# A change to a kernel

A Trainium2 kernel in Tile for eight cores. Each change is traced through the code before it is run; then its result is given, and at the end why.

## The inputs

From the reference program:

~~~python
kernel_name = 'mk_cond_seq_d1_seqx_r4_e9ce3f'
~~~

The reference program's inputs, by name, type and shape, before any split over the cores:

~~~text
x: bfloat16 [2, 1024, 288]
cond_1152: bfloat16 [2, 288]
L0_cond_w_adaln: bfloat16 [288, 1728]
L0_cond_b_adaln: bfloat16 [1728]
L0_cond_w_qkv: bfloat16 [288, 864]
L0_cond_b_qkv: bfloat16 [864]
L0_cond_w_proj: bfloat16 [288, 288]
L0_cond_b_proj: bfloat16 [288]
L0_cond_w_gate: bfloat16 [288, 4]
L0_cond_w1: bfloat16 [4, 288, 1152]
L0_cond_b1: bfloat16 [4, 1152]
L0_cond_w2: bfloat16 [4, 1152, 288]
L0_cond_b2: bfloat16 [4, 288]
~~~

## The kernel

This version passes the check below.

~~~python
from concourse import bass, mybir
F32 = mybir.dt.float32
F16 = mybir.dt.float16
BF16 = mybir.dt.bfloat16
I32 = mybir.dt.int32
U32 = mybir.dt.uint32
ACT = mybir.ActivationFunctionType
OP = mybir.AluOpType
ENG = mybir.EngineType
C = 288
KT = 3
KR = 96
NH = 16
HD = 18
NE = 4
HID = 1152
HT = 9
SHIFT = 40.0
LMIN = 1e29
LMAX = 1e30
SM = HD ** -0.5
GRP = ((0, 6), (6, 6), (12, 4))
GOF = {h: (g, h - h0) for g, (h0, n) in enumerate(GRP) for h in range(h0, h0 + n)}
def input_shard_spec():
    return {"x": ("core_a", ("core_b", "hbm"), None), "cond_1152": ("core_a", None)}
def kernel(tc, ins, outs):
    nc = tc.nc
    out = outs[0]
    x, cond = ins["x"], ins["cond_1152"]
    w_ad, b_ad = ins["L0_cond_w_adaln"], ins["L0_cond_b_adaln"]
    w_qkv, b_qkv = ins["L0_cond_w_qkv"], ins["L0_cond_b_qkv"]
    w_pr, b_pr = ins["L0_cond_w_proj"], ins["L0_cond_b_proj"]
    w_gt = ins["L0_cond_w_gate"]
    w1, b1 = ins["L0_cond_w1"], ins["L0_cond_b1"]
    w2, b2 = ins["L0_cond_w2"], ins["L0_cond_b2"]
    def row(ap1d):
        return ap1d.rearrange("(o n) -> o n", o=1)
    def kr(t):
        return 97 if t == 0 else 96
    with (
        tc.sbuf_pool(name="cst", bufs=1) as cst,
        tc.sbuf_pool(name="wk", bufs=2) as wk,
        tc.sbuf_pool(name="pp", bufs=9) as pp,
        tc.psum_pool(name="ps", bufs=2) as ps,
        tc.manual_schedule(engines={ENG.PE, ENG.Activation, ENG.DVE, ENG.Pool, ENG.SP}),
    ):
        def work(name="w"):
            return ps.tile([128, 512], F32, name=name, tag="w", bufs=2)
        xs = cst.tile([128, 2, C], BF16, name="xs")
        nc.sync.dma_start(out=xs[:], in_=x.rearrange("o (p i) c -> p (o i) c", p=128))
        ccol = cst.tile([96, KT], BF16, name="ccol")
        nc.scalar.dma_start(out=ccol[:], in_=cond.rearrange("o (t k) -> k (o t)", k=96))
        wad = cst.tile([97, KT, 6 * C], BF16, name="wad")
        wadv = w_ad.rearrange("(t k) n -> k t n", k=KR)
        nc.sync.dma_start(out=wad[0:96, :, 0 : 2 * C], in_=wadv[:, :, 0 : 2 * C])
        nc.sync.dma_start(out=wad[96:97, 0, :], in_=row(b_ad))
        wq = cst.tile([97, KT, 3 * C], BF16, name="wq")
        nc.sync.dma_start(out=wq[0:96], in_=w_qkv.rearrange("(t k) n -> k t n", k=KR))
        nc.sync.dma_start(out=wq[96:97, 0, :], in_=row(b_qkv))
        nc.sync.dma_start(out=wad[0:96, :, 2 * C : 6 * C], in_=wadv[:, :, 2 * C : 6 * C])
        wp = cst.tile([97, KT, C], BF16, name="wp")
        nc.sync.dma_start(out=wp[0:96], in_=w_pr.rearrange("(t k) n -> k t n", k=KR))
        nc.sync.dma_start(out=wp[96:97, 0, :], in_=row(b_pr))
        wg = cst.tile([96, KT, NE], BF16, name="wg")
        nc.sync.dma_start(out=wg[:], in_=w_gt.rearrange("(t k) n -> k t n", k=KR))
        b2s = cst.tile([1, NE, C], BF16, name="b2s")
        nc.sync.dma_start(out=b2s[:], in_=b2.rearrange("(o e) n -> o e n", o=1))
        w1s = cst.tile([97, NE, KT, HID], BF16, name="w1s")
        w2s = [cst.tile([128, HT, C], BF16, name=f"w2_{e}") for e in range(NE)]
        warm = cst.tile([1, 1], F32, name="warm")
        nc.vector.memset(warm[:], 0.0)
        nc.scalar.activation(out=warm[:], in_=warm[:], func=ACT.Exp)
        pid = nc.vector.partition_id()
        nshift = cst.tile([128, 1], F32, name="nshift")
        nc.vector.memset(nshift[:], -SHIFT)
        ident = cst.tile([128, 128], F16, name="ident")
        nc.gpsimd.memset(ident[:], 1.0)
        nc.gpsimd.affine_select(
            out=ident[:], in_=ident[:], compare_op=OP.is_equal, fill=0.0, base=0,
            pattern=[[-1, 128]], channel_multiplier=1,
        )
        mask = cst.tile([128, 6], F16, name="mask")
        nc.gpsimd.memset(mask[:], 1.0)
        nc.gpsimd.affine_select(
            out=mask[:], in_=mask[:], compare_op=OP.is_ge, fill=0.0, base=0,
            pattern=[[-HD, 6]], channel_multiplier=1,
        )
        nc.gpsimd.affine_select(
            out=mask[:], in_=mask[:], compare_op=OP.is_ge, fill=0.0, base=HD - 1,
            pattern=[[HD, 6]], channel_multiplier=-1,
        )
        ones1 = cst.tile([1, 128], BF16, name="ones1")
        nc.vector.memset(ones1[:], 1.0)
        scol = cst.tile([97, KT, 128], F16, name="scol")
        nc.vector.memset(scol[96:97, 0, :], 1.0)
        hT = cst.tile([97, KT, 256], F16, name="hT")
        nc.vector.memset(hT[96:97, 0, :], 1.0)
        xnT = [cst.tile([97, KT, 128], F16, name=f"xnT{i}") for i in range(2)]
        aT = [cst.tile([97, KT, 128], F16, name=f"aT{i}") for i in range(2)]
        v_sb = [cst.tile([128, 2, NH, HD + 1], F16, name=f"v{j}") for j in range(4)]
        kT = [cst.tile([128, 3, 256], F16, name=f"kT{j}") for j in range(4)]
        vsend = cst.tile([128, 2, C], F16, name="vsend")
        allk = cst.tile([108, 8, 768], F16, name="allk")
        allv = cst.tile([128, 8, 2 * C], F16, name="allv")
        iota4 = cst.tile([128, NE], F32, name="iota4")
        onec = cst.tile([128, 1], F16, name="onec")
        nc.vector.memset(onec[:], 1.0)
        zz = cst.tile([128, NH * (HD + 1)], F16, name="zz")
        nc.vector.memset(zz[:], 0.0)
        def late_consts():
            for j in range(1, 4):
                nc.gpsimd.memset(kT[j][96:128], 0.0)
            for j in range(4):
                nc.gpsimd.memset(v_sb[j][:, :, :, HD : HD + 1], 1.0)
            for i in range(2):
                nc.gpsimd.memset(xnT[i][96:97, 0, :], 1.0)
                nc.gpsimd.memset(aT[i][96:97, 0, :], 1.0)
            for e in range(NE):
                nc.gpsimd.memset(iota4[:, e : e + 1], float(e))
        def late_weights():
            sink = cst.tile([1, 16], F16, name="sink")
            nc.sync.dma_start(out=sink[:], in_=allv[0:1, 0, 0:16])
            for e in range(NE):
                nc.sync.dma_start(out=w2s[e][:], in_=w2[e].rearrange("(p j) n -> p j n", p=128))
            for e in range(NE):
                nc.sync.dma_start(out=w1s[0:96, e], in_=w1[e].rearrange("(t k) n -> k t n", k=KR))
                nc.sync.dma_start(out=w1s[96:97, e, 0, :], in_=b1[e : e + 1, :])
        modc = cst.tile([96, 4, KT], F32, name="modc")
        scc = cst.tile([97, KT], F16, name="scc")
        nc.vector.memset(scc[96:97], 1.0)
        def silu():
            sth = wk.tile([96, KT], F32, name="sth")
            nc.scalar.activation(out=sth[:], in_=ccol[:], func=ACT.Tanh, scale=0.5)
            sth2 = wk.tile([96, KT], F32, name="sth2")
            nc.vector.tensor_scalar(out=sth2[:], in0=sth[:], scalar1=0.5, scalar2=0.5, op0=OP.mult, op1=OP.add)
            nc.vector.tensor_mul(out=scc[0:96], in0=sth2[:], in1=ccol[:])
        def mod_cols(parts, slot, name):
            pm = work(name)
            n = len(parts)
            for a, part in enumerate(parts):
                for ch in range(KT):
                    for t in range(KT):
                        c0 = part * C + ch * 96
                        nc.tensor.matmul(
                            pm[0:96, a * KT + ch : a * KT + ch + 1],
                            lhsT=wad[0 : kr(t), t, c0 : c0 + 96], rhs=scc[0 : kr(t), t : t + 1],
                            start=(t == 0), stop=(t == KT - 1),
                        )
            nc.vector.tensor_copy(out=modc[:, slot : slot + n], in_=pm[0:96, 0 : n * KT].rearrange("p (a t) -> p a t", a=n))
            nc.vector.tensor_scalar_add(out=modc[:, slot + 1], in0=modc[:, slot + 1], scalar1=1.0)
        half = cst.tile([128, 2], F32, name="half")
        nc.vector.memset(half[:], -0.5)
        euler = cst.tile([128, 1], F32, name="euler")
        nc.vector.memset(euler[:], 2.718281828459045)
        def rsqrt(y, v):
            nc.gpsimd.tensor_scalar(out=y, in0=v, scalar1=1e-6, scalar2=None, op0=OP.add)
            nc.gpsimd.tensor_tensor(out=y, in0=y, in1=half[:, 0 : y.shape[1]], op=OP.pow)
        def ln1():
            mvs = []
            for i in range(2):
                mv = wk.tile([128, 2], F32, name=f"mv{i}")
                st = wk.tile([128, 6], F32, name=f"st{i}", tag="st")
                nc.vector.bn_stats(out=st[:], in_=xs[:, i])
                nc.vector.bn_aggr(out=mv[:], in_=st[:])
                y = wk.tile([128, 1], F32, name=f"rs{i}")
                rsqrt(y[:], mv[:, 1:2])
                mvs.append((mv, y))
            silu()
            xh = [wk.tile([128, C], F16, name=f"xh{i}") for i in range(2)]
            for i in range(2):
                mv, y = mvs[i]
                nc.vector.tensor_scalar(out=xh[i][:], in0=xs[:, i], scalar1=mv[:, 0:1], scalar2=y[:], op0=OP.subtract, op1=OP.mult)
            mod_cols([0, 1], 0, "pm1")
            pt = [ps.tile([96, KT, 256], F16, name=f"pt{a}", tag="s", bufs=2) for a in range(2)]
            for i in range(2):
                for t in range(KT):
                    nc.tensor.transpose(pt[t // 2][:, t, i * 128 : (i + 1) * 128], xh[i][:, t * 96 : (t + 1) * 96], ident[:])
            for t in (2, 0, 1):
                o = hT[0:96, t]
                if t == 2:
                    nc.scalar.activation(out=o, in_=pt[1][:, t], func=ACT.Identity, scale=modc[:, 1, t : t + 1], bias=modc[:, 0, t : t + 1])
                else:
                    nc.vector.tensor_scalar(out=o, in0=pt[0][:, t], scalar1=modc[:, 1, t : t + 1], scalar2=modc[:, 0, t : t + 1], op0=OP.mult, op1=OP.add)
        qs = cst.tile([128, 3, 128], F16, name="qs")
        qbd = [cst.tile([128, NH, 128], F16, name=f"qbd{i}") for i in range(2)]
        def qk_mm(base, g, dst):
            c0 = base + GRP[g][0] * HD
            for t in range(KT):
                nc.tensor.matmul(dst, lhsT=wq[0 : kr(t), t, c0 : c0 + 128], rhs=hT[0 : kr(t), t], start=(t == 0), stop=(t == KT - 1))
        def q_group(g):
            n = GRP[g][1]
            pq = work(f"pq{g}")
            qk_mm(0, g, pq[:, 0:256])
            nc.vector.tensor_mul(
                out=qbd[0][:, GRP[g][0] : GRP[g][0] + n], in0=pq[:, 0:128].unsqueeze(1).broadcast_to([128, n, 128]),
                in1=mask[:, 0:n].unsqueeze(2).broadcast_to([128, n, 128]),
            )
            nc.vector.tensor_copy(out=qs[:, g], in_=pq[:, 128:256])
        def q_late(g):
            n = GRP[g][1]
            nc.vector.tensor_mul(
                out=qbd[1][:, GRP[g][0] : GRP[g][0] + n], in0=qs[:, g].unsqueeze(1).broadcast_to([128, n, 128]),
                in1=mask[:, 0:n].unsqueeze(2).broadcast_to([128, n, 128]),
            )
        pk12 = []
        def k_group(g):
            if g == 0:
                pk = work("pk0")
                qk_mm(C, 0, pk[:, 0:256])
                nc.scalar.copy(out=kT[0][:, 0], in_=pk[:, 0:256])
            elif g == 1:
                pk12.append(work("pk12"))
                qk_mm(C, 1, pk12[0][:, 0:256])
            else:
                qk_mm(C, 2, pk12[0][:, 256:512])
                nc.vector.tensor_copy(out=kT[0][:, 1:3].rearrange("p g n -> p (g n)"), in_=pk12[0][:])
        def v_tile(i):
            pv = work(f"pv{i}")
            for t in range(KT):
                nc.tensor.matmul(pv[:, 0:C], lhsT=hT[0 : kr(t), t, i * 128 : (i + 1) * 128], rhs=wq[0 : kr(t), t, 2 * C : 3 * C], start=(t == 0), stop=(t == KT - 1))
            nc.vector.tensor_copy(out=vsend[:, i], in_=pv[:, 0:C])
            nc.vector.tensor_copy(out=v_sb[0][:, i, :, 0:HD], in_=vsend[:, i].rearrange("p (h d) -> p h d", h=NH))
        def slot(j):
            return (pid // 4) * 4 + (pid + j) % 4
        def recv_k(j):
            nc.vector.tensor_copy(out=kT[j][0:108].rearrange("p g n -> p (g n)").unsqueeze(1), in_=allk[:, bass.ds(slot(j), 1)])
        def recv_v(j):
            nc.vector.tensor_copy(out=v_sb[j][:, :, :, 0:HD], in_=allv[:, bass.ds(slot(j), 1)].rearrange("p o (i h d) -> p (o i) h d", i=2, h=NH))
        gbc = cst.tile([128, 2, C], F32, name="gbc")
        wpg = cst.tile([97, KT, C], F16, name="wpg")
        def mod_rows(a, part):
            pg = work(f"pg{a}")
            for t in range(KT):
                nc.tensor.matmul(pg[:, 0:C], lhsT=scol[0 : kr(t), t], rhs=wad[0 : kr(t), t, part * C : (part + 1) * C], start=(t == 0), stop=(t == KT - 1))
            nc.vector.tensor_copy(out=gbc[:, a], in_=pg[:, 0:C])
        def scale_wp():
            for t in range(KT):
                nc.gpsimd.tensor_mul(out=wpg[0 : kr(t), t], in0=wp[0 : kr(t), t], in1=gbc[0 : kr(t), 0])
        w2g = [cst.tile([128, HT, C], F16, name=f"w2g_{e}") for e in range(NE)]
        b2g = cst.tile([1, NE, C], F16, name="b2g")
        gh = cst.tile([128, C], F16, name="gh")
        def scale_w2(eng, e, a, n=1):
            eng.tensor_mul(
                out=w2g[e][:, 3 * a : 3 * (a + n)], in0=w2s[e][:, 3 * a : 3 * (a + n)],
                in1=gh[:].unsqueeze(1).broadcast_to([128, 3 * n, C]),
            )
        def scale_b2():
            nc.vector.tensor_copy(out=gh[:], in_=gbc[:, 1])
            nc.gpsimd.tensor_mul(out=b2g[:], in0=b2s[:], in1=gh[0:1].unsqueeze(1).broadcast_to([1, NE, C]))
        def span(i, cs, gs=(0, 1, 2)):
            return [(i, h, kt) for c in cs for g in gs for kt in (2 * c, 2 * c + 1)
                    for h in range(GRP[g][0], GRP[g][0] + GRP[g][1])]
        own_b = span(1, (0,), (1, 2))
        tiles = (span(0, (0,), (0,)) + span(1, (0,), (0,)) + span(0, (0,), (1, 2)) + own_b[:4]
                 + span(0, (1, 2, 3)) + own_b[4:] + span(1, (1, 2, 3)))
        NU = len(tiles) // 8
        s_t, p_t = {}, {}
        def scores(u):
            s = ps.tile([128, 2, 4, 128], F32, name=f"s{u}", tag="s", bufs=2)
            tl = tiles[u * 8 : u * 8 + 8]
            for bk in range(2):
                b = tl[bk * 4 : bk * 4 + 4]
                a = 0
                while a < 4:
                    i, h, kt = b[a]
                    g, hl = GOF[h]
                    n = 1
                    while a + n < 4 and b[a + n][2] == kt and GOF[b[a + n][1]][0] == g and b[a + n][1] == h + n:
                        n += 1
                    nc.tensor.matmul(
                        s[:, bk, a : a + n].rearrange("p a q -> p (a q)"),
                        lhsT=kT[kt // 2][:, g, (kt % 2) * 128 : (kt % 2) * 128 + 128],
                        rhs=qbd[i][:, h : h + n].rearrange("p a q -> p (a q)"),
                        start=True, stop=True,
                    )
                    a += n
            s_t[u] = s
        def expu(u):
            p = pp.tile([128, 8, 128], BF16, name=f"p{u}", tag="p")
            nc.scalar.activation(out=p[:], in_=s_t.pop(u)[:].rearrange("p b a q -> p (b a) q"), func=ACT.Exp, scale=SM, bias=nshift[:])
            p_t[u] = p
        po = {}
        def zero_mm(dst, start):
            nc.tensor.matmul(dst[:].rearrange("p h d -> p (h d)"), lhsT=zz[:, 0:128], rhs=zz[:], start=start, stop=not start)
        def pvu(u):
            p = p_t.pop(u)
            last = u in (17, 31)
            for a, (i, h, kt) in enumerate(tiles[u * 8 : u * 8 + 8]):
                first = i not in po
                if first:
                    po[i] = ps.tile([128, NH, HD + 1], F32, name=f"po{i}", tag="o", bufs=2)
                    zero_mm(po[i], True)
                nc.tensor.matmul(po[i][:, h], lhsT=p[:, a], rhs=v_sb[kt // 2][:, kt % 2, h], start=False, stop=False)
            if last:
                zero_mm(po[i], False)
        x1 = cst.tile([128, 2, C], F32, name="x1")
        cw = cst.tile([128, 2, NE], F32, name="cw")
        st8 = {}
        def norm_o(i, src=None):
            o = po[i] if src is None else src
            rl = wk.tile([128, NH], F32, name=f"rl{i}", tag="rl")
            nc.vector.reciprocal(out=rl[:], in_=o[:, :, HD])
            at = wk.tile([128, C], F16, name=f"at{i}", tag="at")
            nc.vector.tensor_mul(
                out=at[:].rearrange("p (h d) -> p h d", h=NH), in0=o[:, :, 0:HD],
                in1=rl[:].unsqueeze(2).broadcast_to([128, NH, HD]),
            )
            st8["at", i] = at
        okc = cst.tile([128, 2], F16, name="okc")
        flag = cst.tile([1, 1], I32, name="flag")
        def check_l(i):
            ok = wk.tile([128, NH], F32, name=f"ok{i}", tag="ok")
            nc.vector.tensor_scalar(out=ok[:], in0=po[i][:, :, HD], scalar1=LMIN, scalar2=None, op0=OP.is_ge)
            nc.vector.scalar_tensor_tensor(out=ok[:], in0=po[i][:, :, HD], scalar=LMAX, in1=ok[:], op0=OP.is_le, op1=OP.mult)
            with nc.allow_low_precision("a count of at most 16 is exact"):
                nc.vector.reduce_sum(out=okc[:, i : i + 1], in_=ok[:], axis=mybir.AxisListType.X)
        def make_flag():
            pf = work("pf")
            for i in range(2):
                nc.tensor.matmul(pf[0:1, 0:1], lhsT=okc[:, i : i + 1], rhs=onec[:], start=(i == 0), stop=(i == 1))
            nc.vector.tensor_scalar(out=flag[:], in0=pf[0:1, 0:1], scalar1=2 * 128 * NH - 0.5, scalar2=None, op0=OP.is_lt)
        def safe_attention(i):
            po_s = ps.tile([128, NH, HD + 1], F32, name=f"pos{i}", tag="o", bufs=2)
            zero_mm(po_s, True)
            with tc.For_i(0, NH) as h:
                sc = ps.tile([128, 4, 256], F32, name=f"ss{i}", tag="s", bufs=2)
                for j in range(4):
                    nc.tensor.matmul(
                        sc[:, j], lhsT=qbd[i][:, bass.ds(h, 1)].rearrange("p o q -> p (o q)"),
                        rhs=kT[j][:, bass.ds((h * 11) // 64, 1)].rearrange("p o k -> p (o k)"), start=True, stop=True,
                    )
                m = wk.tile([128, 1], F32, name=f"m{i}", tag="m")
                nc.vector.reduce_max(out=m[:], in_=sc[:].rearrange("p j k -> p (j k)"), axis=mybir.AxisListType.X)
                nc.vector.tensor_scalar(out=m[:], in0=m[:], scalar1=-SM, scalar2=None, op0=OP.mult)
                p = pp.tile([128, 8, 128], F16, name=f"sp{i}", tag="p")
                nc.scalar.activation(out=p[:].rearrange("p a k -> p (a k)"), in_=sc[:].rearrange("p j k -> p (j k)"), func=ACT.Exp, scale=SM, bias=m[:])
                pt = ps.tile([128, 8, 128], F16, name=f"spt{i}", tag="w", bufs=2)
                for kt in range(8):
                    nc.tensor.transpose(pt[:, kt], p[:, kt], ident[:])
                pT = pp.tile([128, 8, 128], F16, name=f"spT{i}", tag="p")
                nc.vector.tensor_copy(out=pT[:], in_=pt[:])
                for kt in range(8):
                    nc.tensor.matmul(
                        po_s[:, bass.ds(h, 1)].rearrange("p o d -> p (o d)"), lhsT=pT[:, kt],
                        rhs=v_sb[kt // 2][:, kt % 2, bass.ds(h, 1)].rearrange("p o d -> p (o d)"), start=False, stop=False,
                    )
            zero_mm(po_s, False)
            norm_o(i, po_s)
            at_T(i)
        def at_T(i):
            pt = ps.tile([96, KT, 128], F16, name=f"pat{i}", tag="w", bufs=2)
            for t in range(KT):
                nc.tensor.transpose(pt[:, t], st8["at", i][:, t * 96 : (t + 1) * 96], ident[:])
            nc.vector.tensor_copy(out=aT[i][0:96], in_=pt[:])
        def proj(i):
            pj = work(f"pj{i}")
            for t in range(KT):
                nc.tensor.matmul(pj[:, 0:C], lhsT=aT[i][0 : kr(t), t], rhs=wpg[0 : kr(t), t], start=(t == 0), stop=(t == KT - 1))
            nc.vector.tensor_add(out=x1[:, i], in0=pj[:, 0:C], in1=xs[:, i])
            st = wk.tile([128, 6], F32, name=f"st2{i}", tag="st")
            nc.vector.bn_stats(out=st[:], in_=x1[:, i])
            mv = wk.tile([128, 2], F32, name=f"mv2{i}", tag="mv2")
            nc.vector.bn_aggr(out=mv[:], in_=st[:])
            y = wk.tile([128, 1], F32, name=f"y2{i}", tag="y2")
            rsqrt(y[:], mv[:, 1:2])
            xh = wk.tile([128, C], F16, name=f"xh2{i}", tag="xh2")
            nc.vector.tensor_scalar(out=xh[:], in0=x1[:, i], scalar1=mv[:, 0:1], scalar2=y[:], op0=OP.subtract, op1=OP.mult)
            st8["xh", i] = xh
        def xn_T(i):
            pt = ps.tile([96, KT, 128], F16, name=f"pt2{i}", tag="w", bufs=2)
            for t in range(KT):
                nc.tensor.transpose(pt[:, t], st8["xh", i][:, t * 96 : (t + 1) * 96], ident[:])
            for t in range(KT):
                nc.vector.tensor_scalar(out=xnT[i][0:96, t], in0=pt[:, t], scalar1=modc[:, 3, t : t + 1], scalar2=modc[:, 2, t : t + 1], op0=OP.mult, op1=OP.add)
        def gate_mm(i):
            pg = work(f"pgt{i}")
            for t in range(KT):
                nc.tensor.matmul(pg[:, 0:NE], lhsT=xnT[i][0:96, t], rhs=wg[:, t], start=(t == 0), stop=(t == KT - 1))
            lg = wk.tile([128, 8], F32, name=f"lg{i}", tag="lg")
            nc.vector.memset(lg[:], -3.0e38)
            nc.vector.tensor_copy(out=lg[:, 0:NE], in_=pg[:, 0:NE])
            m8 = wk.tile([128, 8], F32, name=f"m8{i}", tag="m8")
            nc.vector.max(out=m8[:], in_=lg[:])
            ix = wk.tile([128, 8], U32, name=f"ix{i}", tag="ix")
            nc.vector.max_index(out=ix[:], in_max=m8[:], in_values=lg[:])
            d = wk.tile([128, 1], F32, name=f"d{i}", tag="d")
            nc.vector.tensor_sub(out=d[:], in0=m8[:, 1:2], in1=m8[:, 0:1])
            ex = wk.tile([128, 1], F32, name=f"ex{i}", tag="ex")
            nc.gpsimd.tensor_tensor(out=ex[:], in0=euler[:], in1=d[:], op=OP.pow)
            ixf = wk.tile([128, 2], F32, name=f"ixf{i}", tag="ixf")
            nc.vector.tensor_copy(out=ixf[:], in_=ix[:, 0:2])
            st8["g", i] = (ixf, ex)
        def gate_fin(i):
            ixf, ex = st8["g", i]
            w = wk.tile([128, 2], F32, name=f"gw{i}", tag="gw")
            nc.vector.tensor_scalar(out=w[:, 0:1], in0=ex[:], scalar1=1.0, scalar2=None, op0=OP.add)
            nc.vector.reciprocal(out=w[:, 0:1], in_=w[:, 0:1])
            nc.vector.tensor_mul(out=w[:, 1:2], in0=w[:, 0:1], in1=ex[:])
            m0 = wk.tile([128, NE], F32, name=f"gm{i}", tag="gm")
            nc.vector.tensor_scalar(out=m0[:], in0=iota4[:], scalar1=ixf[:, 0:1], scalar2=w[:, 0:1], op0=OP.is_equal, op1=OP.mult)
            nc.vector.tensor_scalar(out=cw[:, i], in0=iota4[:], scalar1=ixf[:, 1:2], scalar2=w[:, 1:2], op0=OP.is_equal, op1=OP.mult)
            nc.vector.tensor_add(out=cw[:, i], in0=cw[:, i], in1=m0[:])
        hm = [cst.tile([128, NE * HT, 128], F16, name=f"hm{i}") for i in range(2)]
        pre = hm[1]
        def w1_tiles(i, dst, f0, n):
            for u in range(n):
                e, ht = divmod(f0 + u, HT)
                for t in range(KT):
                    nc.tensor.matmul(
                        dst[:, u], lhsT=w1s[0 : kr(t), e, t, ht : HID : HT], rhs=xnT[i][0 : kr(t), t],
                        start=(t == 0), stop=(t == KT - 1),
                    )
        acc = cst.tile([128, 2, C], F32, name="acc")
        ob = cst.tile([128, 2, C], BF16, name="ob")
        def gelu(i, f0, n, src):
            nc.scalar.activation(out=hm[i][:, f0 : f0 + n], in_=src, func=ACT.Gelu_apprx_tanh)
        def w2_expert(i, e):
            pw = work(f"pw2{i}{e}")
            nc.tensor.matmul(pw[:, 0:C], lhsT=ones1[:], rhs=b2g[:, e], start=True, stop=False)
            for ht in range(HT):
                nc.tensor.matmul(pw[:, 0:C], lhsT=hm[i][:, e * HT + ht], rhs=w2g[e][:, ht], start=False, stop=(ht == HT - 1))
            nc.vector.scalar_tensor_tensor(
                out=(acc if e < NE - 1 else ob)[:, i], in0=pw[:, 0:C], scalar=cw[:, i, e : e + 1],
                in1=(x1 if e == 0 else acc)[:, i], op0=OP.mult, op1=OP.add,
            )
        ln1()
        q_group(0)
        k_group(0)
        k_group(1)
        late_consts()
        q_late(0)
        scores(0)
        k_group(2)
        def exchange():
            with tc.collective(replica_groups=[list(range(8))], shared_outs=[allk[:], allv[:]], sems=2) as cc:
                inc = cc.remote_dma_broadcast_einops(
                    allk[:], kT[0][0:108].rearrange("p g n -> p (g n)"), remote_sem=cc.sems[0], repeat="R p f -> S p R f"
                )
                cc.wait_inc(cc.sems[0], inc, acquire=[allk[:]])
                yield
                inc = cc.remote_dma_broadcast_einops(
                    allv[:], vsend[:].rearrange("p i c -> p (i c)"), remote_sem=cc.sems[1], repeat="R p f -> S p R f"
                )
                cc.wait_inc(cc.sems[1], inc, acquire=[allv[:]])
            late_weights()
            yield
        def w1A(b):
            pw = ps.tile([128, 4, 128], F32, name=f"pwA{b}", tag="w", bufs=2)
            w1_tiles(0, pw, 4 * b, 4)
            nc.vector.tensor_copy(out=pre[:, 4 * b : 4 * b + 4], in_=pw[:])
        def w1_direct(i, f0, n):
            pw = ps.tile([128, 8, 128], F32, name=f"pwD{i}{f0}", tag="s", bufs=2)
            w1_tiles(i, pw, f0, n)
            return lambda: gelu(i, f0, n, pw[:, 0:n])
        hooks = {u: [] for u in range(NU)}
        ex = exchange()
        hooks[0] = [lambda: next(ex), lambda: q_group(1), lambda: q_group(2), lambda: v_tile(0), lambda: v_tile(1), lambda: next(ex)]
        hooks[1] = [lambda: q_late(1)]
        hooks[2] += [lambda: q_late(2), lambda: mod_cols([3, 4], 2, "pm2")]
        hooks[3] += [lambda: recv_k(1), lambda: recv_k(2), lambda: recv_k(3)]
        hooks[6] += [lambda: recv_v(1), lambda: recv_v(2), lambda: recv_v(3)]
        hooks[7] += [lambda: nc.vector.tensor_copy(out=scol[0:96], in_=scc[0:96].unsqueeze(2).broadcast_to([96, KT, 128]))]
        hooks[8] += [lambda: mod_rows(0, 2), scale_wp]
        hooks[10] += [lambda: mod_rows(1, 5), scale_b2]
        hooks[17] += [lambda: norm_o(0)]
        for u, e, a, n in ((11, 0, 0, 1), (12, 0, 1, 2), (13, 1, 0, 1), (14, 1, 1, 2), (15, 2, 0, 1), (16, 2, 1, 1), (17, 2, 2, 1)):
            hooks[u].append(lambda e=e, a=a, n=n: scale_w2(nc.vector, e, a, n))
        for a in range(3):
            hooks[17].append(lambda a=a: scale_w2(nc.gpsimd, 3, a))
        hooks[18] += [lambda: at_T(0), lambda: check_l(0)]
        hooks[20] += [lambda: proj(0)]
        hooks[23] += [lambda: xn_T(0)]
        hooks[24] += [lambda: gate_mm(0), lambda: gate_fin(0)]
        for b in range(6):
            hooks[24 + b].append(lambda b=b: w1A(b))
        npv = 0
        for u in range(NU):
            if u == 0:
                scores(1)
            expu(u)
            if u + 2 < NU:
                scores(u + 2)
            lag = 2 if u < 6 else (4 if u < 9 else 0)
            while npv <= u - lag:
                pvu(npv)
                npv += 1
            for f in hooks[u]:
                f()
        norm_o(1)
        check_l(1)
        gelu(0, 0, 8, pre[:, 0:8])
        pw3 = ps.tile([128, 8, 128], F32, name="pw3", tag="s", bufs=2)
        w1_tiles(0, pw3, 24, 8)
        make_flag()
        at_T(1)
        gelu(0, 8, 8, pre[:, 8:16])
        nc.vector.tensor_copy(out=pre[:, 24:32], in_=pw3[:])
        unsafe = nc.values_load(
            flag[:], engines=(ENG.PE, ENG.Activation, ENG.DVE, ENG.Pool, ENG.SP),
            skip_runtime_bounds_check_because="the flag is the result of a comparison, 0 or 1",
        )
        with tc.If(unsafe != 0):
            safe_attention(0)
            safe_attention(1)
            proj(0)
            xn_T(0)
            gate_mm(0)
            gate_fin(0)
            with tc.For_i(0, NE) as e:
                for h0, n in ((0, 4), (4, 4), (8, 1)):
                    pw = ps.tile([128, 8, 128], F32, name=f"pwS{h0}", tag="s", bufs=2)
                    for u in range(n):
                        for t in range(KT):
                            nc.tensor.matmul(
                                pw[:, u],
                                lhsT=w1s[0 : kr(t), bass.ds(e, 1), t, h0 + u : HID : HT].rearrange("p o k -> p (o k)"),
                                rhs=xnT[0][0 : kr(t), t], start=(t == 0), stop=(t == KT - 1),
                            )
                    nc.vector.tensor_copy(out=pre[:, bass.ds(e * HT + h0, n)], in_=pw[:, 0:n])
            gelu(0, 0, 8, pre[:, 0:8])
            gelu(0, 8, 8, pre[:, 8:16])
        gelu(0, 16, 8, pre[:, 16:24])
        gelu(0, 24, 8, pre[:, 24:32])
        w1_direct(0, 32, 4)()
        proj(1)
        w2_expert(0, 0)
        w2_expert(0, 1)
        xn_T(1)
        w2_expert(0, 2)
        gate_mm(1)
        gate_fin(1)
        w1_direct(1, 0, 8)()
        w1_direct(1, 8, 8)()
        w2_expert(0, 3)
        every = cst.tile([128, 2, 8, C], BF16, name="every")
        outv = out.rearrange("b t c -> (b t) c").rearrange("(r p i) c -> i p r c", r=8, p=128)
        with tc.collective(replica_groups=[list(range(8))], shared_outs=[every[:]], sems=2) as cc:
            def send(i):
                inc = cc.remote_dma_broadcast_einops(every[:, i], ob[:, i], remote_sem=cc.sems[i], repeat="R p f -> S p R f")
                cc.wait_inc(cc.sems[i], inc, acquire=[every[:, i]])
                nc.sync.dma_start(out=outv[i], in_=every[:, i])
            send(0)
            w1_direct(1, 16, 8)()
            w2_expert(1, 0)
            w1_direct(1, 24, 8)()
            w2_expert(1, 1)
            w1_direct(1, 32, 4)()
            w2_expert(1, 2)
            w2_expert(1, 3)
            send(1)
~~~

## The check

Each version is built for the chip and then run in the instruction-level simulator with its race detector on. The run must end, and the outputs must be finite and agree with the reference within bounds. A version can fail by a data race, a semaphore race, a deadlock, NaN or inf, wrong values, a read of memory that it has not written, or a refusal by the build. The simulator fills memory that was never written with NaN and refuses most reads of bytes that still belong to an earlier tile. Tile gives a tile its slot at its first write; tiles of one tag take their slots in the order in which the code first writes them, while other ready work may be reordered; a deadlock over slots is found when the kernel is built.

## Change 1, to the kernel above

~~~diff
--- before.py
+++ after.py
@@ -209,7 +209,7 @@
                 qk_mm(C, 0, pk[:, 0:256])
                 nc.scalar.copy(out=kT[0][:, 0], in_=pk[:, 0:256])
             elif g == 1:
-                pk12.append(work("pk12"))
+                pk12.append(ps.tile([128, 512], F32, name="pk12", tag="o", bufs=2))
                 qk_mm(C, 1, pk12[0][:, 0:256])
             else:
                 qk_mm(C, 2, pk12[0][:, 256:512])
@@ -402,26 +402,26 @@
             nc.vector.tensor_add(out=cw[:, i], in0=cw[:, i], in1=m0[:])
         hm = [cst.tile([128, NE * HT, 128], F16, name=f"hm{i}") for i in range(2)]
         pre = hm[1]
-        def w1_tiles(i, dst, f0, n):
+        def w1_tiles(i, dst, f0, n, o=0):
             for u in range(n):
                 e, ht = divmod(f0 + u, HT)
                 for t in range(KT):
                     nc.tensor.matmul(
-                        dst[:, u], lhsT=w1s[0 : kr(t), e, t, ht : HID : HT], rhs=xnT[i][0 : kr(t), t],
+                        dst[:, o + u], lhsT=w1s[0 : kr(t), e, t, ht : HID : HT], rhs=xnT[i][0 : kr(t), t],
                         start=(t == 0), stop=(t == KT - 1),
                     )
         acc = cst.tile([128, 2, C], F32, name="acc")
         ob = cst.tile([128, 2, C], BF16, name="ob")
         def gelu(i, f0, n, src):
             nc.scalar.activation(out=hm[i][:, f0 : f0 + n], in_=src, func=ACT.Gelu_apprx_tanh)
-        def w2_expert(i, e):
-            pw = work(f"pw2{i}{e}")
-            nc.tensor.matmul(pw[:, 0:C], lhsT=ones1[:], rhs=b2g[:, e], start=True, stop=False)
+        def w2_expert(i, e, c0=0, c1=C):
+            pw = work(f"pw2{i}{e}{c0}")
+            nc.tensor.matmul(pw[:, c0:c1], lhsT=ones1[:], rhs=b2g[:, e, c0:c1], start=True, stop=False)
             for ht in range(HT):
-                nc.tensor.matmul(pw[:, 0:C], lhsT=hm[i][:, e * HT + ht], rhs=w2g[e][:, ht], start=False, stop=(ht == HT - 1))
+                nc.tensor.matmul(pw[:, c0:c1], lhsT=hm[i][:, e * HT + ht], rhs=w2g[e][:, ht, c0:c1], start=False, stop=(ht == HT - 1))
             nc.vector.scalar_tensor_tensor(
-                out=(acc if e < NE - 1 else ob)[:, i], in0=pw[:, 0:C], scalar=cw[:, i, e : e + 1],
-                in1=(x1 if e == 0 else acc)[:, i], op0=OP.mult, op1=OP.add,
+                out=(acc if e < NE - 1 else ob)[:, i, c0:c1], in0=pw[:, c0:c1], scalar=cw[:, i, e : e + 1],
+                in1=(x1 if e == 0 else acc)[:, i, c0:c1], op0=OP.mult, op1=OP.add,
             )
         ln1()
         q_group(0)
@@ -431,6 +431,7 @@
         q_late(0)
         scores(0)
         k_group(2)
+        q_group(1)
         def exchange():
             with tc.collective(replica_groups=[list(range(8))], shared_outs=[allk[:], allv[:]], sems=2) as cc:
                 inc = cc.remote_dma_broadcast_einops(
@@ -438,6 +439,8 @@
                 )
                 cc.wait_inc(cc.sems[0], inc, acquire=[allk[:]])
                 yield
+                v_tile(0)
+                v_tile(1)
                 inc = cc.remote_dma_broadcast_einops(
                     allv[:], vsend[:].rearrange("p i c -> p (i c)"), remote_sem=cc.sems[1], repeat="R p f -> S p R f"
                 )
@@ -454,11 +457,12 @@
             return lambda: gelu(i, f0, n, pw[:, 0:n])
         hooks = {u: [] for u in range(NU)}
         ex = exchange()
-        hooks[0] = [lambda: next(ex), lambda: q_group(1), lambda: q_group(2), lambda: v_tile(0), lambda: v_tile(1), lambda: next(ex)]
-        hooks[1] = [lambda: q_late(1)]
-        hooks[2] += [lambda: q_late(2), lambda: mod_cols([3, 4], 2, "pm2")]
+        hooks[0] = [lambda: next(ex), lambda: q_group(2)]
+        hooks[1] = [lambda: next(ex), lambda: q_late(1)]
         hooks[3] += [lambda: recv_k(1), lambda: recv_k(2), lambda: recv_k(3)]
         hooks[6] += [lambda: recv_v(1), lambda: recv_v(2), lambda: recv_v(3)]
+        hooks[8] += [lambda: mod_cols([3, 4], 2, "pm2")]
+        hooks[10] += [lambda: q_late(2)]
         hooks[7] += [lambda: nc.vector.tensor_copy(out=scol[0:96], in_=scc[0:96].unsqueeze(2).broadcast_to([96, KT, 128]))]
         hooks[8] += [lambda: mod_rows(0, 2), scale_wp]
         hooks[10] += [lambda: mod_rows(1, 5), scale_b2]
@@ -468,16 +472,19 @@
         for a in range(3):
             hooks[17].append(lambda a=a: scale_w2(nc.gpsimd, 3, a))
         hooks[18] += [lambda: at_T(0), lambda: check_l(0)]
-        hooks[20] += [lambda: proj(0)]
-        hooks[23] += [lambda: xn_T(0)]
-        hooks[24] += [lambda: gate_mm(0), lambda: gate_fin(0)]
+        hooks[19] += [lambda: proj(0)]
+        hooks[22] += [lambda: xn_T(0)]
+        hooks[23] += [lambda: gate_mm(0), lambda: gate_fin(0)]
         for b in range(6):
-            hooks[24 + b].append(lambda b=b: w1A(b))
+            hooks[23 + b].append(lambda b=b: w1A(b))
         npv = 0
         for u in range(NU):
             if u == 0:
                 scores(1)
             expu(u)
+            if u == 17:
+                pvu(npv)
+                npv += 1
             if u + 2 < NU:
                 scores(u + 2)
             lag = 2 if u < 6 else (4 if u < 9 else 0)
@@ -486,15 +493,15 @@
                 npv += 1
             for f in hooks[u]:
                 f()
+        check_l(1)
         norm_o(1)
-        check_l(1)
         gelu(0, 0, 8, pre[:, 0:8])
         pw3 = ps.tile([128, 8, 128], F32, name="pw3", tag="s", bufs=2)
-        w1_tiles(0, pw3, 24, 8)
+        w1_tiles(0, pw3, 24, 4)
         make_flag()
+        w1_tiles(0, pw3, 28, 4, 4)
         at_T(1)
         gelu(0, 8, 8, pre[:, 8:16])
-        nc.vector.tensor_copy(out=pre[:, 24:32], in_=pw3[:])
         unsafe = nc.values_load(
             flag[:], engines=(ENG.PE, ENG.Activation, ENG.DVE, ENG.Pool, ENG.SP),
             skip_runtime_bounds_check_because="the flag is the result of a comparison, 0 or 1",
@@ -508,7 +515,7 @@
             gate_fin(0)
             with tc.For_i(0, NE) as e:
                 for h0, n in ((0, 4), (4, 4), (8, 1)):
-                    pw = ps.tile([128, 8, 128], F32, name=f"pwS{h0}", tag="s", bufs=2)
+                    pw = ps.tile([128, 4, 128], F32, name=f"pwS{h0}", tag="w", bufs=2)
                     for u in range(n):
                         for t in range(KT):
                             nc.tensor.matmul(
@@ -517,10 +524,11 @@
                                 rhs=xnT[0][0 : kr(t), t], start=(t == 0), stop=(t == KT - 1),
                             )
                     nc.vector.tensor_copy(out=pre[:, bass.ds(e * HT + h0, n)], in_=pw[:, 0:n])
+            w1_tiles(0, pw3, 24, 8)
             gelu(0, 0, 8, pre[:, 0:8])
             gelu(0, 8, 8, pre[:, 8:16])
         gelu(0, 16, 8, pre[:, 16:24])
-        gelu(0, 24, 8, pre[:, 24:32])
+        gelu(0, 24, 8, pw3[:])
         w1_direct(0, 32, 4)()
         proj(1)
         w2_expert(0, 0)
@@ -532,19 +540,21 @@
         w1_direct(1, 0, 8)()
         w1_direct(1, 8, 8)()
         w2_expert(0, 3)
-        every = cst.tile([128, 2, 8, C], BF16, name="every")
+        every = [cst.tile([128, 8, C], BF16, name="every0")] + [cst.tile([128, 8, C // 2], BF16, name=f"every{a}") for a in (1, 2)]
         outv = out.rearrange("b t c -> (b t) c").rearrange("(r p i) c -> i p r c", r=8, p=128)
-        with tc.collective(replica_groups=[list(range(8))], shared_outs=[every[:]], sems=2) as cc:
-            def send(i):
-                inc = cc.remote_dma_broadcast_einops(every[:, i], ob[:, i], remote_sem=cc.sems[i], repeat="R p f -> S p R f")
-                cc.wait_inc(cc.sems[i], inc, acquire=[every[:, i]])
-                nc.sync.dma_start(out=outv[i], in_=every[:, i])
-            send(0)
+        with tc.collective(replica_groups=[list(range(8))], shared_outs=[t[:] for t in every], sems=3) as cc:
+            def send(k, i, c0, c1):
+                inc = cc.remote_dma_broadcast_einops(every[k][:], ob[:, i, c0:c1], remote_sem=cc.sems[k], repeat="R p f -> S p R f")
+                cc.wait_inc(cc.sems[k], inc, acquire=[every[k][:]])
+                nc.sync.dma_start(out=outv[i][:, :, c0:c1], in_=every[k][:])
+            send(0, 0, 0, C)
             w1_direct(1, 16, 8)()
             w2_expert(1, 0)
             w1_direct(1, 24, 8)()
             w2_expert(1, 1)
             w1_direct(1, 32, 4)()
             w2_expert(1, 2)
-            w2_expert(1, 3)
-            send(1)
+            w2_expert(1, 3, 0, C // 2)
+            send(1, 1, 0, C // 2)
+            w2_expert(1, 3, C // 2, C)
+            send(2, 1, C // 2, C)
~~~

### Trace

1. Hunks in order.
   - `k_group`: `pk12` moves from PSUM tag "w" to tag "o".
   - `w1_tiles` gains an offset `o`. `w2_expert` gains a column range `c0:c1`.
   - `q_group(1)` moves before the exchange. `v_tile(0)` and `v_tile(1)` move into the generator after its first yield, and the second `next(ex)` goes to hook 1.
   - `mod_cols([3, 4])` goes to hook 8 and `q_late(2)` to hook 10.
   - `proj(0)`, `xn_T(0)`, `gate_mm(0)`, `gate_fin(0)` and the `w1A` calls come one unit earlier.
   - At u=17, `pvu` goes before `scores(19)`.
   - `check_l(1)` and `norm_o(1)` swap.
   - `pw3` is filled in two halves, is no longer copied to `pre`, and is read by a gelu after the If. The If refills it, and `pwS` goes to tag "w" with shape [128,4,128].
   - `every` becomes three tiles with three semaphores. The last expert is computed and sent in two column halves.

2. PSUM space. Tag "s" is 4 KiB × 2, which is four banks, and "w" is 2 KiB × 2, which is two. Tag "o" held 16·19·4 = 1216 bytes, padded to one bank. `pk12` is 512·4 = 2048 bytes, exactly one bank, so "o" stays at two. The total is 8 of 8 banks.

3. Does `pk12` block `po`? Order of first writes in "o": `pk12` in `k_group(1)`, `po0` in `pvu(0)` at u=2, `po1` in `pvu(1)` at u=3. The last read of `pk12` is the DVE copy into `kT[0][:, 1:3]` in `k_group(2)`, before the loop. That copy needs only the two `qk_mm` groups ahead of it on PE, so `po1` gets a slot without a cycle. The second `qk_mm` starts after the first group is finished, so clearing the bank's written-bits loses no open sum.

4. Query and key supply. The tiles number 12+12+20+4+96+16+96 = 256, so NU=32. Group 0 fills tiles 0..23 (u=0..2). Group 1 of i=0 is tiles 24..35, with `scores(3)` issued at u=1; `q_group(1)` is earlier. Group 2 of i=0 begins at tile 36, u=4, issued at u=2; `q_group(2)` is in hook 0. Tiles 44..47 use `qbd[1]` heads 6..9; `scores(5)` is issued at u=3, after `q_late(1)` in hook 1.

5. Is `q_late(2)` too late at hook 10? Heads 12..15 of i=1 first occur in `own_b[4:]`, tiles 144..159, u=18 and 19. `scores(18)` is issued at u=16, so the write of `qbd[1]` comes six units earlier. `qs[:, 2]` was written in hook 0.

6. `v_tile` in the generator. The first `next(ex)` stops at the yield in hook 0; the second, in hook 1, runs both `v_tile` calls, then the send of `vsend`, then `late_weights`. The first reader of `v_sb[0]` is `pvu(0)` at u=2, since lag is 2. `recv_v` is in hook 6 and `recv_k` in hook 3, both after the V send is issued. Could DVE block in `recv_k` while its own V send still needs DVE? No: `v_tile`'s copies precede `recv_k` on DVE on every core. The collective now also stays open across `expu(1)` and `scores(3)`; the earlier text already traced compute inside it.

7. Later hooks. `mod_cols([3, 4], 2, "pm2")` writes `modc[:, 2:4]` at u=8; the first read is `xn_T(0)` at u=22. It reads `wad` columns 3C..5C, which the third `wad` DMA loads. Hook 19 `proj(0)` follows `at_T(0)` in hook 18; `wpg` dates from hook 8. In hook 23 the gates come first, then `w1A(0)`; six calls end in hook 28 and cover `pre` 0..23. `w1s` is written by the tracked DMAs of `late_weights`.

8. u=17. After u=16, `npv` is 17. `pvu(17)` then runs after `expu(17)`, `npv` becomes 18, and the while loop adds nothing at lag 0. Tiles 136..143 are the last of i=0, so `last` closes `po[0]`. Then `norm_o(0)` in the hook reads a finished tile. At the end, `check_l(1)` and `norm_o(1)` only both read `po[1]`.

9. `pw3` on the normal path. The first call writes f=24..27 at offsets 0..3, one 2 KiB bank; the second writes 28..31 at 4..7, the other. All eight slices are written before the gelu. `make_flag` uses another tile of "w" between the halves. The gelu reads [128,8,128] F32 from PSUM on ScalarE, which is allowed, and writes `hm[0]` 24..31. `pre[24:32]` lost its copy; does anything read it? The former reader now takes `pw3[:]`, and `hm[1]` 24..31 is rewritten by `w1_direct(1, 24, 8)` before `w2_expert(1, e)` reads it.

10. `pw3` on the If path. It holds one "s" slot from before the If until after it. `ss0` needs one slot, which is free since `expu(31)` consumed `s31`. `ss1` follows the release of `ss0`. Slots come from a free pool, so `ss1` takes that same slot and need not wait for `pw3`. `pwS` would have shared this slot three ways; in "w" it has two slots and at most four slices, 2 KiB. The widths n=4,4,1 fit. `pos0` and `pos1` use "o", whose `po` readers are finished.

11. Values on that path. `w1_tiles(0, pw3, 24, 8)` follows `xn_T(0)`, so it uses the corrected `xnT[0]`, and `start` overwrites the old sums. The loop also fills `pre` 16..23 before the outer gelu. Tile orders the PE write before the ScalarE read across the If.

12. `w2_expert` halves. For (0,144) and (144,288), bias, weights, `acc` and `ob` use the same columns. Each half has its own "w" tile; the name contains c0. The free pool hands the second half a slot when `pw2` of expert 2 is drained. Writing `ob[:, 1, 144:288]` while the first half's remote DMA reads columns 0..143 touches disjoint bytes.

13. Exchange of outputs. `every0` is 8·288·2 = 4608 bytes and the others 2304 each, 9216 in all, the old total. Each destination is [128, 8, f], as `every[:, i]` was. Each send increments its own semaphore 0, 1 or 2, so no wait can be met by another send. The Trainium skill warns against sharing one semaphore between DMAs in flight; this avoids it. `outv[i][:, :, c0:c1]` is [128, 8, 144], matching the source, and the two stores for i=1 write disjoint columns. The builder's handling of three shared outputs is not printed, though a list of two with two semaphores is already used.

14. Weighing. The riskiest new access is `pw3` read after the If while `ss0` and `ss1` share the remaining slot; it closes by allocation from the free pool and by `pwS` moving to "w". The next is the three-way output send, closed by `cc.sems[k]` with one tile each. No step ends in a fault, so the forecast is that the version passes.

Verdict before the run: it passes the check (chance of passing: 83 in 100).

### Result

The version passed the check.

## Why change 1 passed

A near version deadlocked:

~~~text
concourse.bass_interp.DeadlockException: Deadlock detected!
Tile pwS0_1184 (needed by I-1172, BassTileLoopBlock from kernel.py::516) is waiting for a slot of tag 's' of pool 'ps' (bufs=2); only 1 of that tag's slots is held (by pw3_977), but this control-flow block can't start until as many are free as its body uses.
If the tiles on a line above must be live at the same time, raise bufs= for their tag or give some of them another tag.
Core 0, ins I-1217, InstMatmult from kernel.py::409 deadlocked waiting for instruction I-1172, BassTileLoopBlock from kernel.py::516 to start in instruction I-1217
[cut]
~~~

From that version to this one:

~~~diff
--- before.py
+++ after.py
@@ -516,5 +516,5 @@
             with tc.For_i(0, NE) as e:
                 for h0, n in ((0, 4), (4, 4), (8, 1)):
-                    pw = ps.tile([128, 8, 128], F32, name=f"pwS{h0}", tag="s", bufs=2)
+                    pw = ps.tile([128, 4, 128], F32, name=f"pwS{h0}", tag="w", bufs=2)
                     for u in range(n):
                         for t in range(KT):
~~~

The riskiest place is the fallback branch. `pw3` takes a slot of tag "s" before the If, and `gelu(0, 24, 8, pw3[:])` reads it after the If, so it is held through the whole branch. Only one of the two "s" slots remains inside it.

The line that keeps this right is `pw = ps.tile([128, 4, 128], F32, name=f"pwS{h0}", tag="w", bufs=2)`. The near version differs only there, with `[128, 8, 128]` and `tag="s"`. Its message says that `pwS0_1184` waits for a slot of "s" while `pw3_977` holds one, and that the loop block "can't start until as many are free as its body uses". The body's three `pwS` tiles use both slots of "s". The matmul in `w1_tiles` that is named as blocked is likely the refill `w1_tiles(0, pw3, 24, 8)`: it comes after the loop in the branch, and `pw3` cannot be released before the later gelu. That closes the cycle.

In "w" no tile lives across the loop, so both slots are free. The largest `n` is 4, so a `pwS` tile fits one 2 KiB bank. The `safe_attention` loops each use a single "s" tile, `ss0` or `ss1`, so one free slot is enough for them. The kernel before the change drained `pw3` with `nc.vector.tensor_copy(out=pre[:, 24:32], in_=pw3[:])` before the If.

On a chip. No chip run of this version is shown, and a pass in the simulator leaves that open.

The trace in hindsight. The forecast was right, and steps 10 and 14 decided it: `pw3` holds an "s" slot across the If, one slot serves `ss0` and then `ss1`, and `pwS` sits in "w". Step 10 did not state the rule in the message, that a loop block needs all the slots its body uses before it starts; its "shared this slot three ways" is false, since in the near version the loop could not start at all with one slot free, but the conclusion stands.

Step 4 holds: tiles 44..47 are `own_b[:4]`, heads 6..9, and its counts 256 and NU=32 recount. Step 5 is loose: of `own_b[4:]`, tiles 144..151 are still heads 6..11, so heads 12..15 of i=1 first occur in tiles 152..159, all in u=19, and `scores(19)` is issued at u=17, which leaves one unit more than it says.

Step 13 left the builder's handling of three shared outputs open; the pass settles it for this kernel. Step 10's free-pool claim for `ss1` rested on builder behaviour and agrees with the pass.

To carry over. When a PSUM tile is made to live across an If, count the slots of its tag that are left, and compare them with what each loop block inside the branch uses in its whole body.
